# First-layer GNN schedule reworked: degree one-hots, row normalisation, table products in alternating PSUM banks, and the first aggregation tile

A Trainium2 kernel in raw Bass, reviewed for correctness before it was run.

## The reference

~~~python
import numpy as np
import jax
import jax.numpy as jnp
def _softmax(x, axis=-1):
    return jax.nn.softmax(x, axis=axis)
def _gelu(x):
    return jax.nn.gelu(x, approximate=True)
def _silu(x):
    return jax.nn.silu(x)
def _sigmoid(x):
    return jax.nn.sigmoid(x)
def _layernorm(x, axis=-1, eps=1e-05):
    m = jnp.mean(x, axis=axis, keepdims=True)
    v = jnp.var(x, axis=axis, keepdims=True)
    return (x - m) / jnp.sqrt(v + eps)
def _scatter_add(tgt, idx, src, axis=0):
    return tgt.at[idx].add(src)
def _segment_sum(src, seg, n):
    return jax.ops.segment_sum(src, seg, n)
kernel_name = 'mk_gnn_ffn_d1_gnn_r32_6f23ae'
def setup_inputs(seed: int=0):
    np.random.seed(seed)
    _w = jnp.asarray
    def _rec_inputs():
        import jax
        import jax.numpy as jnp
        _gk = jax.random.key(seed)
        x = -0.0002117 + 1 * jax.random.normal(jax.random.fold_in(_gk, 1), (3125, 256), jnp.float32)
        src = jax.random.randint(jax.random.fold_in(_gk, 2), (50000,), 0, 3125, jnp.int32)
        dst = jax.random.randint(jax.random.fold_in(_gk, 3), (50000,), 0, 3125, jnp.int32)
        _o = jnp.argsort(dst, stable=True)
        src = src[_o]
        dst = dst[_o]
        edge_weight = 0.000714719 + 1.00021 * jax.random.normal(jax.random.fold_in(_gk, 12), (50000,), jnp.float32)
        return (x, src, dst, edge_weight)
    x, src, dst, edge_weight = _rec_inputs()
    def _L0_gnn_setup():
        import jax, jax.numpy as jnp
        import numpy as np
        N = 3125
        E = 100000
        D = 256
        LN_EPS = 1e-05
        def _safe(x):
            return jnp.nan_to_num(x, nan=0.0, posinf=0.0, neginf=0.0)
        def _layernorm(h, g, b):
            mu = jnp.mean(h, axis=-1, keepdims=True)
            var = jnp.mean(jnp.square(h - mu), axis=-1, keepdims=True)
            return (h - mu) * jax.lax.rsqrt(var + LN_EPS) * g + b
        def _gcn_conv(h, row, col, ew, dis, W, b):
            xw = h @ W
            norm = dis[row] * ew * dis[col]
            msg = norm[:, None] * xw[row]
            agg = jax.ops.segment_sum(msg, col, num_segments=N)
            agg = agg + (dis * dis)[:, None] * xw
            return agg + b
        key = jax.random.key(seed)
        ks = jax.random.split(key, 8)
        x = jax.random.normal(ks[0], (N, D), dtype=jnp.float32)
        edge_index = jax.random.randint(ks[1], (2, E), 0, N, dtype=jnp.int64)
        edge_weight = jax.random.normal(ks[2], (E,), dtype=jnp.float32)
        s = 1.0 / np.sqrt(D)
        W1 = jax.random.uniform(ks[3], (D, D), jnp.float32, -s, s)
        W2 = jax.random.uniform(ks[4], (D, D), jnp.float32, -s, s)
        b1 = jax.random.uniform(ks[5], (D,), jnp.float32, -s, s)
        b2 = jax.random.uniform(ks[6], (D,), jnp.float32, -s, s)
        ln_g1 = jnp.ones((D,), jnp.float32)
        ln_b1 = jnp.zeros((D,), jnp.float32)
        ln_g2 = jnp.ones((D,), jnp.float32)
        ln_b2 = jnp.zeros((D,), jnp.float32)
        return dict(x=x, edge_index=edge_index, edge_weight=edge_weight, W1=W1, b1=b1, ln_g1=ln_g1, ln_b1=ln_b1, W2=W2, b2=b2, ln_g2=ln_g2, ln_b2=ln_b2)
    _L0_gnn_all = _L0_gnn_setup()
    _L0_gnn_in = {k: v for k, v in _L0_gnn_all.items() if k in ('W1', 'b1', 'ln_g1', 'ln_b1', 'W2', 'b2', 'ln_g2', 'ln_b2')}
    del _L0_gnn_all
    def _L0_ffn_setup():
        import jax, jax.numpy as jnp
        import numpy as np
        B, S, H, F, E, K = (8, 128, 256, 512, 16, 2)
        EPS = 1e-05
        key = jax.random.key(seed)
        ks = jax.random.split(key, 9)
        sc = 0.02
        return {'x': jax.random.normal(ks[0], (B, S, H), dtype=jnp.float32), 'gate_w': jax.random.normal(ks[1], (H, E), dtype=jnp.float32) * sc, 'gate_b': jnp.zeros((E,), dtype=jnp.float32), 'w1': jax.random.normal(ks[2], (E, H, F), dtype=jnp.float32) * sc, 'b1': jnp.zeros((E, F), dtype=jnp.float32), 'w2': jax.random.normal(ks[3], (E, F, H), dtype=jnp.float32) * sc, 'b2': jnp.zeros((E, H), dtype=jnp.float32), 'gamma': jnp.ones((H,), dtype=jnp.float32), 'beta': jnp.zeros((H,), dtype=jnp.float32)}
    _L0_ffn_all = _L0_ffn_setup()
    _L0_ffn_in = {k: v for k, v in _L0_ffn_all.items() if k in ('gate_w', 'gate_b', 'w1', 'b1', 'w2', 'b2', 'gamma', 'beta')}
    del _L0_ffn_all
    return {'x': x, 'src': src, 'dst': dst, 'edge_weight': edge_weight, 'L0_gnn_W1': _L0_gnn_in['W1'], 'L0_gnn_b1': _L0_gnn_in['b1'], 'L0_gnn_ln_g1': _L0_gnn_in['ln_g1'], 'L0_gnn_ln_b1': _L0_gnn_in['ln_b1'], 'L0_gnn_W2': _L0_gnn_in['W2'], 'L0_gnn_b2': _L0_gnn_in['b2'], 'L0_gnn_ln_g2': _L0_gnn_in['ln_g2'], 'L0_gnn_ln_b2': _L0_gnn_in['ln_b2'], 'L0_ffn_gate_w': _L0_ffn_in['gate_w'], 'L0_ffn_gate_b': _L0_ffn_in['gate_b'], 'L0_ffn_w1': _L0_ffn_in['w1'], 'L0_ffn_b1': _L0_ffn_in['b1'], 'L0_ffn_w2': _L0_ffn_in['w2'], 'L0_ffn_b2': _L0_ffn_in['b2'], 'L0_ffn_gamma': _L0_ffn_in['gamma'], 'L0_ffn_beta': _L0_ffn_in['beta']}
def reference(x, src, dst, edge_weight, L0_gnn_W1, L0_gnn_b1, L0_gnn_ln_g1, L0_gnn_ln_b1, L0_gnn_W2, L0_gnn_b2, L0_gnn_ln_g2, L0_gnn_ln_b2, L0_ffn_gate_w, L0_ffn_gate_b, L0_ffn_w1, L0_ffn_b1, L0_ffn_w2, L0_ffn_b2, L0_ffn_gamma, L0_ffn_beta):
    import jax
    import jax.numpy as jnp
    def _L0_gnn_ref(x, edge_index, edge_weight, W1, b1, ln_g1, ln_b1, W2, b2, ln_g2, ln_b2):
        import jax, jax.numpy as jnp
        import numpy as np
        N = 3125
        E = 100000
        D = 256
        LN_EPS = 1e-05
        def _safe(x):
            return jnp.nan_to_num(x, nan=0.0, posinf=0.0, neginf=0.0)
        def _layernorm(h, g, b):
            mu = jnp.mean(h, axis=-1, keepdims=True)
            var = jnp.mean(jnp.square(h - mu), axis=-1, keepdims=True)
            return (h - mu) * jax.lax.rsqrt(var + LN_EPS) * g + b
        def _gcn_conv(h, row, col, ew, dis, W, b):
            xw = h @ W
            norm = dis[row] * ew * dis[col]
            msg = norm[:, None] * xw[row]
            agg = jax.ops.segment_sum(msg, col, num_segments=N)
            agg = agg + (dis * dis)[:, None] * xw
            return agg + b
        row, col = (edge_index[0], edge_index[1])
        h = _safe(x)
        ew = jnp.clip(jnp.abs(_safe(edge_weight.reshape(-1))), 1e-06, None)
        deg = jax.ops.segment_sum(ew, col, num_segments=N) + 1.0
        dis = jax.lax.rsqrt(deg)
        for W, b, g, be in ((W1, b1, ln_g1, ln_b1), (W2, b2, ln_g2, ln_b2)):
            h_res = h
            h = _gcn_conv(h, row, col, ew, dis, W, b)
            h = _safe(h)
            h = _safe(_layernorm(h, g, be))
            h = jax.nn.relu(h)
            h = _safe(h)
            h = _safe(h + h_res)
        return h
    def _L0_ffn_ref(x, gate_w, gate_b, w1, b1, w2, b2, gamma, beta):
        import jax, jax.numpy as jnp
        import numpy as np
        B, S, H, F, E, K = (8, 128, 256, 512, 16, 2)
        EPS = 1e-05
        gate_logits = x @ gate_w + gate_b
        topk_vals, topk_idx = jax.lax.top_k(gate_logits, K)
        topk_w = jax.nn.softmax(topk_vals, axis=-1)
        h = jax.nn.relu(jnp.einsum('bsh,ehf->bsef', x, w1) + b1)
        expert_out = jnp.einsum('bsef,efh->bseh', h, w2) + b2
        sel = jnp.take_along_axis(expert_out, topk_idx[:, :, :, None], axis=2)
        moe = jnp.sum(topk_w[..., None] * sel, axis=2)
        y = x + moe
        mu = jnp.mean(y, axis=-1, keepdims=True)
        var = jnp.var(y, axis=-1, keepdims=True)
        return (y - mu) / jnp.sqrt(var + EPS) * gamma + beta
    edge_index = jnp.stack([src, dst])
    x = x + _L0_gnn_ref(_layernorm(x, axis=-1), edge_index, edge_weight, L0_gnn_W1, L0_gnn_b1, L0_gnn_ln_g1, L0_gnn_ln_b1, L0_gnn_W2, L0_gnn_b2, L0_gnn_ln_g2, L0_gnn_ln_b2)
    x = x + _L0_ffn_ref(_layernorm(x, axis=-1)[None], L0_ffn_gate_w, L0_ffn_gate_b, L0_ffn_w1, L0_ffn_b1, L0_ffn_w2, L0_ffn_b2, L0_ffn_gamma, L0_ffn_beta)[0]
    return x
_drawn_inputs = setup_inputs
def setup_inputs(seed=0):
    import zlib
    import numpy as np
    out = dict(_drawn_inputs(seed))
    spreads = {'L0_gnn_ln_g1': (1.0, 0.2),
     'L0_gnn_ln_b1': (0.0, 0.1),
     'L0_gnn_ln_g2': (1.0, 0.2),
     'L0_gnn_ln_b2': (0.0, 0.1),
     'L0_ffn_gate_b': (0.0, 0.388),
     'L0_ffn_b1': (0.0, 0.8),
     'L0_ffn_b2': (0.0, 0.356),
     'L0_ffn_gamma': (1.0, 0.2),
     'L0_ffn_beta': (0.0, 0.1)}
    factors = {'L0_ffn_w1': 3.011}
    for name, (base, spread) in spreads.items():
        noise = np.random.default_rng([zlib.crc32(name.encode()), seed]).standard_normal(out[name].shape)
        drawn = base * np.exp(spread * noise) if base else spread * noise
        out[name] = jnp.asarray(drawn.astype(out[name].dtype))
    for name, factor in factors.items():
        out[name] = (out[name] * factor).astype(out[name].dtype)
    return out
~~~

## The kernel before

This version passed the check below.

Parts that the change does not touch are left out, as marked.

~~~python
from contextlib import ExitStack
import concourse.bass as bass
from concourse import mybir
F32 = mybir.dt.float32
F16 = mybir.dt.float16
BF16 = mybir.dt.bfloat16
I32 = mybir.dt.int32
U32 = mybir.dt.uint32
U16 = mybir.dt.uint16
ALU = mybir.AluOpType
ACT = mybir.ActivationFunctionType
AX_X = mybir.AxisListType.X
P = 128
N, D, E = 3125, 256, 50000
EXPERTS, F = 16, 512
EPS = 1e-5
KD, KF = D // P, F // P
NT = -(-N // P)
LAST = N - (NT - 1) * P
SBE = 2 * P
SFULL = E // SBE
SREST = E - SFULL * SBE
SBS = SFULL + 1
SC = -(-SBS // P)
SH = P // 2
SG = -(-SBS // SH)
COLS = SG * P
PAIRED = SBS // 2
CH = 4
CHUNKS = SBS // CH
VT = -(-(N + SFULL) // P)
VSIZE = NT * P * P
ARING, MRING, DRING, DG = 3, 3, 3, 8
KBANKS, ACT_BANK = 2, 2
CONSTS, LIMIT_CONSTS, LATE_CONSTS = 5, 8, 9 + 4 + 3 + 7
PAD_DST, MID, BIG = 3400, 1600.0, 3.0e38
PAIRS = -(-NT // 2)
DEG_COLS = [g * P + half * SH + c for g in range(SG) for half in range(2) for c in range(0, min(SH, SBS - g * SH), DG)]
HOT_FIRST, HOT_STEP = 4, 3
HOT_LAST = HOT_FIRST + (3 * len(DEG_COLS) - 1) // HOT_STEP
LOWS = -(-NT * P // 512)
LOW_CHUNK = 8
P_MEAN, P_SHIFT, P_DEG = 9, 22, HOT_LAST + 4
T_APPLY, APPLY_STEP, T_TAB, TAB_STEP, T_DEG = 46, 4, 88, 2, 2 * P_DEG
T_SCALE = max(2 * P_DEG + 6, T_TAB + TAB_STEP * NT + 2)
T_TILE, TILE_STEP = T_SCALE + 4, 2
P_GUARD = T_APPLY // 2 + 2
ACT_PAIRS = tuple(range(20, 54, 2)) + tuple(range(56, PAIRED - 1, 4))
DVE_PAIRS = tuple(p for p in range(PAIRED) if p not in ACT_PAIRS)
SIDE, PART_OPS, PART_SPAN = 6, 24, 13
SECONDS = 16 * (CH * ((CHUNKS + 1) // 2) - 1)
def by_act(p):
    return p in ACT_PAIRS
def part_pair(g, j):
    return 4 + (g - 1) * PART_SPAN + j // 2 + (j >= SIDE)
def hot_pair(i):
    return HOT_FIRST + (3 * i + 2) // HOT_STEP
BANKS, BANK = 8, 512
GROUPS = (1, 2, 3, 4, 5, 5, 5)
XRING, DIAGS, OWN_DIAGS = 3, 12, 4
BLOCKS = (2 * N + EXPERTS * (P - 1)) // P
REGION = NT * P
ROWTILES = EXPERTS * NT + BLOCKS
WGROUP = 4
IDS = 12
TURN = 4
FIXED = 4
DYN = BLOCKS - FIXED
RARE = 6
HALVED, HALF_TILES = (23, 24, 25), 13
UPS_IN_TIME, UPS_LATE, DOWNS_LATE = (12, 13, 14, 15, 6, 7, 8, 9, 10, 11), (5,), (5, 6, 12)
IDS_FIRST = 10
PARTS, SPLIT_LAYERS = 3, 2
def place_of_expert(e):
    return (e + TURN) % EXPERTS
def program(nc, x, src, dst, edge_weight, gw1, gb1, gg1, gn1, gw2, gb2, gg2, gn2,
            gate_w, gate_b, ew1, eb1, ew2, eb2, gamma, beta, out):
    adj = nc.dram_tensor("weights_by_cell", (VT * VSIZE, 1), F32, kind="Internal").ap()
    x2_dram = nc.dram_tensor("normalised_rows", (NT * P, D), F32, kind="Internal").ap()
    home = nc.dram_tensor("token_and_home_of_slot", (ROWTILES * P, 2), I32, kind="Internal").ap()
    planes = nc.dram_tensor("expert_rows_by_token", (2 * REGION + ROWTILES * P, D), F32, kind="Internal").ap()
    with ExitStack() as outer:
        def sem(name):
            return outer.enter_context(nc.semaphore(name))
        def keep(name, shape, dt=F32):
            return outer.enter_context(nc.sbuf_tensor(name, shape, dt))
# ... lines 87 to 102 left out
        ps = outer.enter_context(nc.psum_tensor("ps", [P, BANKS * BANK], F32))
# ... lines 104 to 117 left out
def gnn(nc, sem, g):
# ... lines 119 to 128 left out
    with ExitStack() as ctx:
        def sb(name, shape, dt=F32):
            return ctx.enter_context(nc.sbuf_tensor(name, shape, dt))
        RSIZE, TSIZE = ARING * (VSIZE // P), NT * D
        ring = w1[:, 0:RSIZE].rearrange("p (a f) -> p a f", a=ARING)
        second_rows = w1[:, RSIZE:RSIZE + TSIZE].rearrange("p (n d) -> p n d", d=D)
        low = w2[:, 0:NT * P + 1]
# ... lines 136 to 145 left out
        HALF = VSIZE // P // 2
# ... lines 147 to 192 left out
        deg = sb("deg", [P, NT])
        dis = sb("dis", [P, NT])
        ones_f = sb("ones_f", [P, 1])
        stats = sb("stats", [P, 2, 6])
# ... lines 197 to 202 left out
        v_of = sb("v_of", [P, VT])
        wmat = sb("wmat", [P, 2, KD, D])
        vec = sb("vec", [P, 6, D])
        beta = sb("beta_b", [P, D])
        ht = sb("ht", [P, 2, KD, P])
        ov = layer[:, 0:2 * D].rearrange("p (k d) -> p k d", k=2)
        ov_parts = layer[:, 0:PARTS * D].bitcast(BF16).rearrange("p (k c d) -> p k c d", k=2, c=PARTS)
# ... lines 210 to 236 left out
        blank_ready, picked_dst, late_consts, x_sums, x_mean = (
            sem(n) for n in ("blank_ready", "picked_dst", "late_consts", "x_sums", "x_mean"))
        blanked = [sem(f"blanked{k}") for k in range(2)]
        v = sem("vector_chain")
        ends_ready, weights_ready, turned_w, cols_ready, part_ready = (
            sem(n) for n in ("ends_ready", "weights_ready", "turned_w", "cols_ready", "part_ready"))
        limits_in, limits_ps, limits_ready = sem("limits_in"), sem("limits_ps"), sem("limits_ready")
        keyrow_act = sem("keyrow_act")
        keyrow_ps, same_ready, same_by_act, apart, wsum_ps, w_ready = (
            sem(n) for n in ("keyrow_ps", "same_ready", "same_by_act", "apart", "wsum_ps", "w_ready"))
        hot_ready, hot_used, deg_ready, dis_ready = (
            sem(n) for n in ("hot_ready", "hot_used", "deg_ready", "dis_ready"))
        roots_ready, shift_ready, applied, marked, h_ready = (
            sem(n) for n in ("roots_ready", "shift_ready", "applied", "marked", "h_ready"))
        passed_ready, low_ps, low_ready = sem("passed_ready"), sem("low_ps"), sem("low_ready")
        turned, ht_ready, prod_ps, prod_read = sem("turned"), sem("ht_ready"), sem("prod_ps"), sem("prod_read")
        tab_ready = [sem(f"tab_ready{q}") for q in range(2)]
        firsts = [sem(f"firsts{k}") for k in range(2)]
        seconds = [sem(f"seconds{k}") for k in range(2)]
        cells_blank, half_in, x1_kept = sem("cells_blank"), sem("half_in"), sem("x1_kept")
        loaded = [sem(f"loaded{k}") for k in range(ARING)]
        ov_high, ov_left, ov_mid = sem("ov_high"), sem("ov_left"), sem("ov_mid")
        ov_ps, ov_ready, fold_ready, combined, agg_read = (
            sem(n) for n in ("ov_ps", "ov_ready", "fold_ready", "folded", "agg_read"))
        y_made, y_marked, var_y, std_y, z_made, z_marked, z_ready = (
            sem(n) for n in ("y_made", "y_marked", "var_y", "std_y", "z_made", "z_marked", "z_ready"))
        xt_in = [sem(f"xt_in{k}") for k in range(2)]
        xt_used, var_x, std_x = sem("xt_used"), sem("var_x"), sem("std_x")
        unplaced_out, x2_ready, x2_turned, x2t_ready, logit_ps, logit_read = (
            sem(n) for n in ("unplaced_out", "x2_ready", "x2_turned", "x2t_ready", "logit_ps", "logit_read"))
        chosen, rank_ps, rank_read, slot_ready, total_ps = (
            sem(n) for n in ("chosen", "rank_ps", "rank_read", "slot_ready", "total_ps"))
        routing = sem("routing")
        def order(k):
            return (0, k) if k < VT else (1, 2 * VT - 1 - k)
        def place_of(k):
            return order(k)[1] % ARING if k < VT + ARING else place_of(k - ARING)
        def loads_of(k):
            return sum(place_of(j) == place_of(k) for j in range(k + 1) if not VT <= j < VT + ARING)
        def in_parts(k):
            return order(k)[0] < SPLIT_LAYERS
        def ov_bank(k):
            return bank(k % 2 if k else 6, 0, D)
        def done_at(q, vt):
            if q:
                return [vt] if vt < NT else []
            if vt < 2:
                return []
            return [vt - 2] if vt < VT - 1 else list(range(vt - 2, NT))
        with nc.Block(no_gpsimd_drain=True) as block:
            @block.sync
            def _(sp):
                full = (SG - 1) * SH
                sp.dma_start(e_int[0:SH, 0, :], dst[0:SH * SBE].rearrange("(s e) -> s e", e=SBE)).then_inc(edges_first, 16)
                for half in range(2):
                    sp.dma_start(e_w[half * SH:(half + 1) * SH, 0, :],
                                 edge_weight[0:SH * SBE].rearrange("(s h q) -> h s q", h=2, q=P)[half]).then_inc(weights_first, 16)
                sp.dma_start(e_int[0:SH, 1:SG - 1, :], dst[SH * SBE:full * SBE].rearrange("(g s e) -> s g e", s=SH, e=SBE)).then_inc(edges_in, 16)
                for half in range(2):
# ... lines 296 to 306 left out
                for t in range(VT):
# ... lines 308 to 311 left out
                    if t == 3:
                        for k, a in enumerate((g["gw1"], g["gw2"])):
                            sp.dma_start(wmat[:, k, :, :], a.rearrange("(k p) d -> p k d", p=P)).then_inc(small_in, 16)
                        for k, name in enumerate(("gb1", "gg1", "gn1", "gb2", "gg2", "gn2")):
                            sp.dma_start(vec[:, k, :],
# ... lines 317 to 329 left out
                for k in range(2 * VT):
# ... lines 331 to 339 left out
                    if k >= ARING:
                        sp.wait_ge(ov_ps, k - ARING + 1)
                    cells = adj[t * VSIZE:(t + 1) * VSIZE, :].rearrange("(p f) a -> p (f a)", p=P)
                    if k in HALVED:
                        cut = HALF_TILES * P
                        sp.wait_ge(loaded[place_of(k - 1)], 16 * loads_of(k - 1))
                        sp.dma_start(ring[:, place_of(k), 0:cut], cells[:, 0:cut]).then_inc(half_in, 16)
                        sp.dma_start(ring[:, place_of(k), cut:], cells[:, cut:]).then_inc(loaded[place_of(k)], 16)
                    else:
                        sp.dma_start(ring[:, place_of(k), :], cells).then_inc(loaded[place_of(k)], 16)
                    if VT + 4 <= k < VT + 9:
                        load_down(sp, k - VT - 4)
# ... lines 352 to 355 left out
                    for at in (3, 2, 1):
                        if k == 58 - 8 * at:
                            sp.wait_ge(fold_ready, 53 - 8 * at)
                            load_down(sp, at - TURN + EXPERTS)
                sp.wait_ge(ov_ps, 2 * VT - 2)
                for e in (3, 4):
                    load_up(sp, e)
                sp.wait_ge(ov_ps, 2 * VT - 1)
                for e in range(3):
                    load_up(sp, e)
                sp.wait_ge(ov_ps, 2 * VT)
                sp.wait_ge(agg_read, 2 * NT - 1)
                for e in UPS_IN_TIME:
# ... lines 369 to 492 left out
            def _(dve):
# ... lines 494 to 506 left out
                def part(g, j):
# ... lines 508 to 528 left out
                    elif j == 5:
                        dve.tensor_scalar(ew, ew, 1e-6, None, ALU.max).then_inc(weights_ready, 1)
                    elif j == 6:
                        dve.wait_ge(turned_w, g + 1)
# ... lines 533 to 671 left out
                for p in range(2, PAIRED):
# ... lines 673 to 685 left out
                    if p == P_DEG:
                        dve.wait_ge(hot_used, len(DEG_COLS))
                        dve.tensor_reduce(deg[:, :], bank(6, 0, 3 * NT).rearrange("p (c n) -> p n c", c=3), AX_X, ALU.add).then_inc(deg_ready, 1)
                        link(dve.memset(xt, 0.0))
                    if p == P_DEG + 2:
                        dve.wait_ge(roots_ready, 2)
                        dve.reciprocal(dis[:, :], dis[:, :]).then_inc(dis_ready, 1)
                weigh(CHUNKS - 1)
                dve.wait_ge(low_ready, LOWS)
# ... lines 695 to 711 left out
                def finish_tile(q, d, i, nxt, r_seat=None):
                    bias, gain, shift = (vec[:, 3 * q + k, :] for k in range(3))
                    dve.tensor_tensor(u, bank(2 + i % 3, 0, D), tab[q][:, d, :], ALU.add).then_inc(agg_read, 1)
                    dve.wait_ge(agg_read, i + 1)
                    dve.scalar_tensor_tensor(y, u, dis[:, d:d + 1], bias, ALU.mult, ALU.add).then_inc(y_made, 1)
                    if nxt is not None:
                        folding(nxt)
# ... lines 719 to 731 left out
                    to = z if q else h[:, d, :]
                    dve.scalar_tensor_tensor(to, y, 0.0, h[:, d, :], ALU.max, ALU.add).then_inc(z_made, 1)
                    dve.wait_ge(z_marked, i + 1)
                    dve.copy_predicated(to, mark[:, 1, 0:D].bitcast(I32), zeros[:, 0:D]).then_inc(z_ready, 1)
# ... lines 736 to 752 left out
                def choose(r, nxt=None):
# ... lines 754 to 760 left out
                    if nxt is not None:
                        take_rest(nxt)
                    link(dve.tensor_scalar(which[:, :], top_at[:, 0:2], EXPERTS - 1.0, None, ALU.min))
                    if nxt is not None:
                        take_low(nxt)
# ... lines 766 to 787 left out
                for k in range(2 * VT):
                    q, t = order(k)
                    nxt = k + 1 if k + 1 < 2 * VT else None
                    if not (q == 1 and done_at(1, order(k - 1)[1]) and i - NT >= 2):
                        take_rest(k)
                        take_low(k)
# ... lines 794 to 813 left out
            def _(act):
# ... lines 815 to 838 left out
                for t in range(NT):
                    act.activation(h[:, t, :], xin[:, t, :], ACT.Copy, accum_out=x_tot[:, t:t + 1]).then_inc(x_sums, 1)
                act.wait_ge(x_mean, 1)
                act.wait_ge(x_sums, NT)
                for t in range(NT):
                    act.activation(h[:, t, :], xin[:, t, :], ACT.Square, bias=x_off[:, t:t + 1], accum_out=x_tot[:, t:t + 1]).then_inc(x_sums, 1)
                act.wait_ge(x_sums, 2 * NT)
                act.activation(rstd[:, :], x_tot[:, :], ACT.Sqrt, bias=eps[:, 0:1], scale=1.0 / D).then_inc(roots_ready, 1)
                act.wait_ge(cols_ready, 1)
                def take_turned(i):
                    act.wait_ge(turned, i + 1)
                    if i >= 2:
                        act.wait_ge(prod_ps, i - 1)
                    act.activation(ht[:, i % 2, :, :].rearrange("p c q -> p (c q)"), bank(7, 0, D),
                                   ACT.Copy).then_inc(ht_ready, 1)
                def take_product(i):
                    q, t = divmod(i, NT)
                    act.wait_ge(prod_ps, i + 1)
                    if q == 0:
                        act.activation(tab[0][:, t, :], bank(3, 0, D), ACT.Copy).then_inc(prod_read, 1)
                    else:
                        act.activation(tab[1][:, t, :], bank(6, 0, D), ACT.Copy,
                                       scale=dis[:, t:t + 1]).then_inc(tab_ready[1], 1)
                def act_compare(p):
                    a = ACT_PAIRS.index(p)
                    act.wait_ge(part_ready, 2 * p // SH + 1)
                    act.wait_ge(keyrow_act, a + 1)
                    if a:
                        act.wait_ge(same_by_act, a)
                    for k in range(2):
                        for half in range(2):
                            c = col(2 * p + k, half)
                            act.activation(key_gap[:, k, half, :], bank(ACT_BANK, k * SBE, (k + 1) * SBE), ACT.Abs,
                                           bias=key[:, c:c + 1], scale=-1.0).then_inc(apart, 1)
                    act.wait_ge(apart, 4 * (a + 1))
                    if a:
                        act.wait_ge(wsum_ps, 2 * ACT_PAIRS[a - 1] + 2)
                    act.activation(same[:, MRING, :, :, :].rearrange("p s h q -> p (s h q)"),
                                   key_gap.rearrange("p s h q -> p (s h q)"), ACT.Relu, bias=ones_f[:, 0:1], scale=-1.0).then_inc(same_by_act, 1)
                for s in range(SBS):
                    if s == 2 * ACT_PAIRS[0] - 5:
                        act_compare(ACT_PAIRS[0])
                    if s % 2 == 1 and by_act(s // 2) and s // 2 != ACT_PAIRS[-1]:
                        act_compare(ACT_PAIRS[ACT_PAIRS.index(s // 2) + 1])
                    if s == T_DEG:
                        act.wait_ge(deg_ready, 1)
                        act.activation(dis[:, :], deg[:, :], ACT.Sqrt, bias=ones_f[:, 0:1]).then_inc(roots_ready, 1)
                    if s >= T_APPLY and (s - T_APPLY) % APPLY_STEP == 0 and (s - T_APPLY) // APPLY_STEP < PAIRS:
                        k = (s - T_APPLY) // APPLY_STEP
                        w = min(2, NT - 2 * k) * D
                        if k == 0:
                            act.wait_ge(shift_ready, 1)
                        for t in range(2 * k, min(NT, 2 * k + 2)):
                            act.activation(h[:, t, :], xin[:, t, :], ACT.Identity, bias=shift0[:, t:t + 1],
                                           scale=rstd[:, t:t + 1]).then_inc(applied, 1)
                        act.wait_ge(applied, min(NT, 2 * k + 2))
                        if k >= 2:
                            act.wait_ge(h_ready, k - 1)
                        act.activation(mark[:, k % 2, 0:w], h[:, 2 * k:2 * k + w // D, :].rearrange("p n d -> p (n d)"),
                                       ACT.Identity, bias=zeros[:, 0:1], scale=0.0).then_inc(marked, 1)
                    if s >= T_TAB and (s - T_TAB) % TAB_STEP == 0 and (s - T_TAB) // TAB_STEP <= NT:
                        t = (s - T_TAB) // TAB_STEP
                        if t < NT:
                            take_turned(t)
                        if t > 0:
                            take_product(t - 1)
                    if s >= T_SCALE:
                        if s == T_SCALE:
                            act.wait_ge(dis_ready, 1)
                            act.wait_ge(prod_read, NT)
                        for t in range(s - T_SCALE, min(NT, s + 1 - T_SCALE)):
                            act.activation(tab[0][:, t, :], tab[0][:, t, :], ACT.Copy, scale=dis[:, t:t + 1]).then_inc(tab_ready[0], 1)
                def take_out(k):
                    act.wait_ge(ov_ps, k + 1)
                    if k >= 2:
                        act.wait_ge(combined, k - 1)
                    if in_parts(k):
                        act.activation(ov_parts[:, k % 2, 0, :], ov_bank(k), ACT.Copy).then_inc(ov_high, 1)
                        act.wait_ge(ov_left, k + 1)
                        act.activation(ov_parts[:, k % 2, 1, :], ov_rest, ACT.Copy).then_inc(ov_mid, 1)
                    else:
                        act.activation(ov[:, k % 2, :], ov_bank(k), ACT.Copy).then_inc(ov_ready, 1)
                def marks(q, d, i):
                    act.wait_ge(y_made, i + 1)
                    act.activation(mark[:, 0, 0:D], y, ACT.Identity, bias=zeros[:, 0:1], scale=0.0).then_inc(y_marked, 1)
                    act.wait_ge(var_y, i + 1)
                    act.activation(small[:, 0, 2:3], small[:, 0, 1:2], ACT.Sqrt, bias=eps[:, 0:1]).then_inc(std_y, 1)
                    act.wait_ge(z_made, i + 1)
                    act.activation(mark[:, 1, 0:D], z if q else h[:, d, :], ACT.Identity, bias=zeros[:, 0:1],
                                   scale=0.0).then_inc(z_marked, 1)
                    if q == 1:
                        r = i - NT
# ... lines 931 to 940 left out
                def take_x2(r):
# ... lines 942 to 944 left out
                    if r >= 2:
                        act.wait_ge(logit_ps, r - 1)
                    act.activation(ht[:, r % 2, :, :].rearrange("p c q -> p (c q)"), bank(7, 0, D), ACT.Copy).then_inc(x2t_ready, 1)
                    act.dma_start(x2_dram[d * P:d * P + m, :], x2[0:m, r % XRING, :]).then_inc(x2_out[r % XRING], 16)
                act.wait_ge(h_ready, PAIRS)
# ... lines 950 to 953 left out
                for k in range(2 * VT):
                    q, t = order(k)
                    take_out(k)
                    if 3 <= t < VT and q == 0:
                        take_turned(NT + t - 3)
                        if t == 3:
# ... lines 960 to 973 left out
            def _(pe):
# ... lines 975 to 1010 left out
                def weigh(s):
                    k, j = divmod(s, CH)
                    if j == 0 and k >= 2:
                        pe.wait_ge(w_ready, k - 1)
                    p = s // 2
# ... lines 1016 to 1023 left out
                def degrees(i):
                    pe.wait_ge(hot_ready, i + 1)
                    for k in range(DG):
                        mm = pe.matmul(bank(6, 0, 3 * NT), hot[:, i % DRING, :, k],
                                       hot_w[:, i % DRING, :, :, k].rearrange("p a b -> p (a b)"),
                                       start=(i == 0 and k == 0), stop=(i == len(DEG_COLS) - 1 and k == DG - 1))
                    mm.then_inc(hot_used, 1)
                def turn(i):
                    q, t = divmod(i, NT)
                    if q:
                        pe.wait_ge(z_ready, t + 1)
                    else:
                        pe.wait_ge(h_ready, t // 2 + 1)
                    if i >= 1:
                        pe.wait_ge(ht_ready, i)
                    for c in range(KD):
                        a = c * P
                        mm = pe.transpose(bank(7, a, a + P), h[:, t, c * P:(c + 1) * P], ident[:, :])
                    mm.then_inc(turned, 1)
                def product(i):
                    q, t = divmod(i, NT)
                    pe.wait_ge(ht_ready, i + 1)
                    if 1 <= i <= NT:
                        pe.wait_ge(prod_read, i)
                    if i > NT:
                        pe.wait_ge(tab_ready[1], i - NT)
                    for c in range(KD):
                        mm = pe.matmul(bank(6 if q else 3, 0, D), ht[:, i % 2, c, :], wmat[:, q, c, :],
                                       start=(c == 0), stop=(c == KD - 1))
                    mm.then_inc(prod_ps, 1)
                def limits():
                    pe.wait_ge(late_consts, LIMIT_CONSTS)
                    pe.wait_ge(limits_in, 1)
                    for c in range(SC):
                        pe.matmul(bank(6, 0, VT), ones[:, :], begun[:, c, :], start=(c == 0), stop=(c == SC - 1))
                    for c in range(SC):
                        w = P // CH
                        mm = pe.matmul(bank(6, BANK // 2 + c * w, BANK // 2 + (c + 1) * w), chunk_hi[:, c:c + 1].to_broadcast([P, P]), chunk_sel[:, :],
                                       start=True, stop=True)
                    mm.then_inc(limits_ps, 1)
                pe.wait_ge(consts, CONSTS)
                turn_part(0)
                for d in range(KBANKS):
                    key_rows(DVE_PAIRS[d], d, keyrow_ps)
                pe.wait_ge(cols_ready, 1)
                for s in range(SBS):
# ... lines 1070 to 1081 left out
                    if s % CH == CH - 1:
                        k = s // CH - LOW_CHUNK
                        if 0 <= k < LOWS:
                            pe.wait_ge(passed_ready, 1)
                            if k > 0:
                                pe.wait_ge(low_ready, k)
                            w = min(BANK, NT * P - k * BANK)
                            for c in range(SC):
                                mm = pe.matmul(bank(3, 0, w), ones[:, :], passed[:, c, k * BANK:k * BANK + w], start=(c == 0), stop=(c == SC - 1))
                            mm.then_inc(low_ps, 1)
                    if s >= T_TAB and (s - T_TAB) % TAB_STEP == 0 and (s - T_TAB) // TAB_STEP <= NT:
                        t = (s - T_TAB) // TAB_STEP
                        if t == 0:
                            pe.wait_ge(small_in, 16 * 11)
                            pe.wait_ge(low_ready, LOWS)
                            pe.wait_ge(part_ready, SG)
                        if t < NT:
                            turn(t)
                        if t > 0:
                            product(t - 1)
                    if s >= T_TILE and (s - T_TILE) % TILE_STEP == 0 and (s - T_TILE) // TILE_STEP < NT:
                        n = (s - T_TILE) // TILE_STEP
                        if n == 0:
                            pe.wait_ge(deg_ready, 1)
                            pe.wait_ge(loaded[place_of(0)], 16)
                        pe.wait_ge(tab_ready[0], n + 1)
                        mm = pe.matmul(bank(6, 0, D), ring[:, place_of(0), n * P:(n + 1) * P], tab[0][:, n, :],
                                       start=(n == 0), stop=(n == NT - 1))
                        if n == NT - 1:
                            mm.then_inc(ov_ps, 1)
                def combine(k):
                    q, t = order(k)
                    lo, hi = max(t - 2, 0), min(t, NT - 1)
                    pe.wait_ge(fold_ready, k + 1)
                    pe.wait_ge(ov_ready, k + 1)
                    for d in range(lo, hi + 1):
                        i = NT + NT - 1 - d if q else d
                        begins = t == min(d + 2, VT - 1) if q else t == d
                        ends = t == d if q else t == min(d + 2, VT - 1)
                        if begins and i >= 3:
                            pe.wait_ge(agg_read, i - 2)
                        cols = slice((d - lo) * P, (d - lo + 1) * P)
                        if in_parts(k):
                            for c in range(PARTS):
                                mm = pe.matmul(bank(2 + i % 3, 0, D), fold_bits[:, k % 2, cols], ov_parts[:, k % 2, c, :],
                                               start=begins and c == 0, stop=ends and c == PARTS - 1)
                        else:
                            mm = pe.matmul(bank(2 + i % 3, 0, D), fold[:, k % 2, cols], ov[:, k % 2, :], start=begins, stop=ends)
                    mm.then_inc(combined, 1)
                def turn_x2(r):
                    pe.wait_ge(x2_ready, r + 1)
                    pe.wait_ge(x2t_ready, r) if r else pe.wait_ge(ht_ready, 2 * NT)
                    for c in range(KD):
                        mm = pe.transpose(bank(7, c * P, (c + 1) * P), x2[:, r % XRING, c * P:(c + 1) * P], ident[:, :])
                    mm.then_inc(x2_turned, 1)
                def gate(r):
# ... lines 1138 to 1140 left out
                    for c in range(KD):
                        mm = pe.matmul(bank(6, 0, EXPERTS), ht[:, r % 2, c, :], gwt[:, c, :], start=(c == 0), stop=(c == KD - 1))
                    mm.then_inc(logit_ps, 1)
                def count(r):
# ... lines 1145 to 1150 left out
                for k in range(1, 2 * VT):
# ... lines 1152 to 1154 left out
                    else:
                        pe.wait_ge(loaded[place_of(k)], 16 * loads_of(k))
                    if k >= 2:
                        pe.wait_ge(ov_ready, k - 1)
                    for s in range(NT):
                        if k in HALVED and s == HALF_TILES:
                            pe.wait_ge(loaded[place_of(k)], 16 * loads_of(k))
                        if s == (8 if order(k - 1)[0] else 7):
                            combine(k - 1)
                        if q == 0 and t >= 4:
                            if s == 8:
                                turn(NT + t - 4)
                            if s == 12:
                                product(NT + t - 4)
                        if k == VT:
# ... lines 1170 to 1173 left out
                            if s >= NT - 2:
                                turn(NT + s)
                                product(NT + s)
                            pe.wait_ge(tab_ready[1], s + 1)
                        if k >= VT + 4 and s == 10:
                            count(k - VT - 4)
                        if k >= VT + 3:
                            if s == 7:
                                turn_x2(k - VT - 3)
                            if s == 12:
                                gate(k - VT - 3)
                        mm = pe.matmul(bank(k % 2, 0, D), ring[:, place_of(k), s * P:(s + 1) * P], tab[q][:, s, :],
                                       start=(s == 0), stop=(s == NT - 1))
                    mm.then_inc(ov_ps, 1)
                turn_x2(NT - 2)
                combine(2 * VT - 1)
# ... lines 1190 to 1197 left out
def experts(nc, sem, g):
# ... lines 1199 to 1204 left out
    ps_slot, ps_a, ps_b, ps_c, ps_d = g["ps_slot"], g["ps_a"], g["ps_b"], g["ps_c"], g["ps_d"]
    ring, LAG = 6, 5
    usual = BLOCKS - RARE
    assert usual % 2 == 0 and usual > FIXED + ring
# ... lines 1209 to 1212 left out
    with ExitStack() as ctx:
        def sb(name, shape, dt=F32):
            return ctx.enter_context(nc.sbuf_tensor(name, shape, dt))
        with ExitStack() as inner:
            def sbi(name, shape, dt=F32):
                return inner.enter_context(nc.sbuf_tensor(name, shape, dt))
# ... lines 1219 to 1255 left out
            with nc.Block(no_gpsimd_drain=True) as block:
                @block.gpsimd
                def _(pool):
# ... lines 1259 to 1265 left out
                    def fetch(b):
                        if b >= ring:
                            pool.wait_ge(x_turned, b - ring + 1)
                            pool.wait_ge(x_added, b - ring + 1)
                        pool.wait_ge(ids_in[b % IDS], 16 * (b // IDS + 1))
                        pool.indirect_dma_start(
                            xb[:, b % ring, :], None, x2_dram[0:N, :],
                            bass.IndirectOffsetOnAxis(ap=ids[:, b % IDS, 0:1].bitcast(U32), axis=0)).then_inc(xb_in[b % ring], 16)
                    def send(b):
                        pool.wait_ge(y_ready, b + 3)
# ... lines 1276 to 1326 left out
                def _(pe):
# ... lines 1328 to 1366 left out
                    def load_expert(b):
# ... lines 1368 to 1371 left out
                        if b >= FIXED:
                            pe.reg_load(regs[b % ring:b % ring + 1], w_off[0:1, b - FIXED:b - FIXED + 1])
                    def turned(b):
                        turn_x(b, b % ring, b // ring + 1)
                    def block_of_rows(b, last):
# ... lines 1377 to 1395 left out
                def _(act):
# ... lines 1397 to 1400 left out
                    act.wait_ge(b1_ps, 1)
                    act.activation(b1t[:, :], pb, ACT.Copy).then_inc(b1_ready, 1)
                    act.wait_ge(ids_in[FIXED - 1], 16)
                    load_b2(act, 0, FIXED, b2_in)
                    act.dma_start(gam[:, :], gamma.rearrange("(a d) -> a d", a=1).to_broadcast([P, D])).then_inc(gb_in, 16)
                    regs = [act.alloc_register(f"expert_a{k}") for k in range(2)]
                    def stage(k):
                        e = act.snap(regs[k], min_val=0, max_val=EXPERTS - 1)
                        act.activation(w1s[:, k, :, :].rearrange("p c f -> p (c f)"), w1[:, bass.ds(e * (KD * F), KD * F)],
                                       ACT.Copy).then_inc(w1_ready, 1)
                    def copy_x(b, s):
                        act.wait_ge(x_turned, b + 1)
                        act.activation(xt[:, s, :, :].rearrange("p c q -> p (c q)"), px[s], ACT.Copy).then_inc(xt_ready, 1)
                    def next_block(b):
                        if b == FIXED:
# ... lines 1416 to 1444 left out
                def _(dve):
# ... lines 1446 to 1483 left out
                    def add_x(b, s, e):
                        if b >= 2:
                            dve.wait_ge(y_out[s], 16 * (b // 2))
                        dve.wait_ge(xb_in[b % ring], 16 * (b // ring + 1))
                        if b == FIXED:
                            dve.wait_ge(b2_rest, 32)
                        bias = b2b[:, e * D:(e + 1) * D] if type(e) is int else b2b[:, bass.ds(e * D, D)]
                        dve.tensor_tensor(yb[:, s, :], xb[:, b % ring, :], bias, ALU.add).then_inc(x_added, 1)
                    def add_out(b, s):
                        dve.wait_ge(x_added, b + 1)
# ... lines 1494 to 1523 left out
def combine(nc, sem, g, sb, diag, gam, gb_in, diag_ready):
# ... lines 1525 to 1527 left out
    TMPS = 4
# ... lines 1529 to 1544 left out
    with nc.Block() as block:
# ... lines 1546 to 1573 left out
        def _(act):
            for t in range(NT + 2):
# ... lines 1576 to 1584 left out
                if t >= 2:
                    p = t - 2
                    act.wait_ge(y_used, p + 1)
                    act.activation(res[:, p, :], tmp[:, p % TMPS, :], ACT.Copy, scale=rstd[:, p % TMPS:p % TMPS + 1]).then_inc(scaled, 1)
        @block.gpsimd
        def _(pool):
# ... lines 1591 to 1611 left out
_INS = ["x", "src", "dst", "edge_weight", "L0_gnn_W1", "L0_gnn_b1", "L0_gnn_ln_g1", "L0_gnn_ln_b1", "L0_gnn_W2",
        "L0_gnn_b2", "L0_gnn_ln_g2", "L0_gnn_ln_b2", "L0_ffn_gate_w", "L0_ffn_gate_b", "L0_ffn_w1", "L0_ffn_b1",
        "L0_ffn_w2", "L0_ffn_b2", "L0_ffn_gamma", "L0_ffn_beta"]
def kernel(**inputs):
# ... lines 1616 to 1621 left out
    for name in _INS:
        a = _np.ascontiguousarray(inputs[name])
        arrays[f"in_{name}_dram"] = a
        args.append(nc.dram_tensor(f"in_{name}_dram", a.shape, _mybir.dt.from_np(a.dtype), kind="ExternalInput").ap())
    args.append(nc.dram_tensor("out_0_dram", (N, D), _mybir.dt.float32, kind="ExternalOutput").ap())
# ... lines 1627 to 1630 left out
~~~

## The change

The degree sums are brought forward so that `dis` is known before the first-layer table is built. Each product `h @ W1` can then be scaled by `dis` as the Scalar engine takes it out of PSUM, which removes the separate in-place scaling pass and the `prod_read` semaphore. First-layer products alternate between banks 3 and 6, so one can be computed while the previous one is read. Table building is spread over the edge-weighing loop at one tile per four steps, and the first aggregation tile moves behind that loop.

~~~diff
--- before.py
+++ after.py
@@ -35,16 +35,14 @@
 CONSTS, LIMIT_CONSTS, LATE_CONSTS = 5, 8, 9 + 4 + 3 + 7
 PAD_DST, MID, BIG = 3400, 1600.0, 3.0e38
 PAIRS = -(-NT // 2)
 DEG_COLS = [g * P + half * SH + c for g in range(SG) for half in range(2) for c in range(0, min(SH, SBS - g * SH), DG)]
-HOT_FIRST, HOT_STEP = 4, 3
+HOT_FIRST, HOT_STEP = 4, 5
 HOT_LAST = HOT_FIRST + (3 * len(DEG_COLS) - 1) // HOT_STEP
 LOWS = -(-NT * P // 512)
 LOW_CHUNK = 8
 P_MEAN, P_SHIFT, P_DEG = 9, 22, HOT_LAST + 4
-T_APPLY, APPLY_STEP, T_TAB, TAB_STEP, T_DEG = 46, 4, 88, 2, 2 * P_DEG
-T_SCALE = max(2 * P_DEG + 6, T_TAB + TAB_STEP * NT + 2)
-T_TILE, TILE_STEP = T_SCALE + 4, 2
+T_APPLY, APPLY_STEP, T_TAB, TAB_STEP, T_DEG = 34, 4, 90, 4, 2 * P_DEG
 P_GUARD = T_APPLY // 2 + 2
 ACT_PAIRS = tuple(range(20, 54, 2)) + tuple(range(56, PAIRED - 1, 4))
 DVE_PAIRS = tuple(p for p in range(PAIRED) if p not in ACT_PAIRS)
 SIDE, PART_OPS, PART_SPAN = 6, 24, 13
@@ -248,9 +246,9 @@
             sem(n) for n in ("hot_ready", "hot_used", "deg_ready", "dis_ready"))
         roots_ready, shift_ready, applied, marked, h_ready = (
             sem(n) for n in ("roots_ready", "shift_ready", "applied", "marked", "h_ready"))
         passed_ready, low_ps, low_ready = sem("passed_ready"), sem("low_ps"), sem("low_ready")
-        turned, ht_ready, prod_ps, prod_read = sem("turned"), sem("ht_ready"), sem("prod_ps"), sem("prod_read")
+        turned, ht_ready, prod_ps = sem("turned"), sem("ht_ready"), sem("prod_ps")
         tab_ready = [sem(f"tab_ready{q}") for q in range(2)]
         firsts = [sem(f"firsts{k}") for k in range(2)]
         seconds = [sem(f"seconds{k}") for k in range(2)]
         cells_blank, half_in, x1_kept = sem("cells_blank"), sem("half_in"), sem("x1_kept")
@@ -276,8 +274,10 @@
         def in_parts(k):
             return order(k)[0] < SPLIT_LAYERS
         def ov_bank(k):
             return bank(k % 2 if k else 6, 0, D)
+        def product_bank(i):
+            return bank(6 if i >= NT or i % 2 else 3, 0, D)
         def done_at(q, vt):
             if q:
                 return [vt] if vt < NT else []
             if vt < 2:
@@ -853,13 +853,10 @@
                                    ACT.Copy).then_inc(ht_ready, 1)
                 def take_product(i):
                     q, t = divmod(i, NT)
                     act.wait_ge(prod_ps, i + 1)
-                    if q == 0:
-                        act.activation(tab[0][:, t, :], bank(3, 0, D), ACT.Copy).then_inc(prod_read, 1)
-                    else:
-                        act.activation(tab[1][:, t, :], bank(6, 0, D), ACT.Copy,
-                                       scale=dis[:, t:t + 1]).then_inc(tab_ready[1], 1)
+                    act.activation(tab[q][:, t, :], product_bank(i), ACT.Copy,
+                                   scale=dis[:, t:t + 1]).then_inc(tab_ready[q], 1)
                 def act_compare(p):
                     a = ACT_PAIRS.index(p)
                     act.wait_ge(part_ready, 2 * p // SH + 1)
                     act.wait_ge(keyrow_act, a + 1)
@@ -897,18 +894,14 @@
                         act.activation(mark[:, k % 2, 0:w], h[:, 2 * k:2 * k + w // D, :].rearrange("p n d -> p (n d)"),
                                        ACT.Identity, bias=zeros[:, 0:1], scale=0.0).then_inc(marked, 1)
                     if s >= T_TAB and (s - T_TAB) % TAB_STEP == 0 and (s - T_TAB) // TAB_STEP <= NT:
                         t = (s - T_TAB) // TAB_STEP
+                        if t == 0:
+                            act.wait_ge(dis_ready, 1)
                         if t < NT:
                             take_turned(t)
                         if t > 0:
                             take_product(t - 1)
-                    if s >= T_SCALE:
-                        if s == T_SCALE:
-                            act.wait_ge(dis_ready, 1)
-                            act.wait_ge(prod_read, NT)
-                        for t in range(s - T_SCALE, min(NT, s + 1 - T_SCALE)):
-                            act.activation(tab[0][:, t, :], tab[0][:, t, :], ACT.Copy, scale=dis[:, t:t + 1]).then_inc(tab_ready[0], 1)
                 def take_out(k):
                     act.wait_ge(ov_ps, k + 1)
                     if k >= 2:
                         act.wait_ge(combined, k - 1)
@@ -1042,14 +1035,14 @@
                     mm.then_inc(turned, 1)
                 def product(i):
                     q, t = divmod(i, NT)
                     pe.wait_ge(ht_ready, i + 1)
-                    if 1 <= i <= NT:
-                        pe.wait_ge(prod_read, i)
+                    if 2 <= i < NT:
+                        pe.wait_ge(tab_ready[0], i - 1)
                     if i > NT:
                         pe.wait_ge(tab_ready[1], i - NT)
                     for c in range(KD):
-                        mm = pe.matmul(bank(6 if q else 3, 0, D), ht[:, i % 2, c, :], wmat[:, q, c, :],
+                        mm = pe.matmul(product_bank(i), ht[:, i % 2, c, :], wmat[:, q, c, :],
                                        start=(c == 0), stop=(c == KD - 1))
                     mm.then_inc(prod_ps, 1)
                 def limits():
                     pe.wait_ge(late_consts, LIMIT_CONSTS)
@@ -1094,22 +1087,19 @@
                         if t == 0:
                             pe.wait_ge(small_in, 16 * 11)
                             pe.wait_ge(low_ready, LOWS)
                             pe.wait_ge(part_ready, SG)
+                            pe.wait_ge(deg_ready, 1)
                         if t < NT:
                             turn(t)
                         if t > 0:
                             product(t - 1)
-                    if s >= T_TILE and (s - T_TILE) % TILE_STEP == 0 and (s - T_TILE) // TILE_STEP < NT:
-                        n = (s - T_TILE) // TILE_STEP
-                        if n == 0:
-                            pe.wait_ge(deg_ready, 1)
-                            pe.wait_ge(loaded[place_of(0)], 16)
-                        pe.wait_ge(tab_ready[0], n + 1)
-                        mm = pe.matmul(bank(6, 0, D), ring[:, place_of(0), n * P:(n + 1) * P], tab[0][:, n, :],
-                                       start=(n == 0), stop=(n == NT - 1))
-                        if n == NT - 1:
-                            mm.then_inc(ov_ps, 1)
+                pe.wait_ge(loaded[place_of(0)], 16)
+                for n in range(NT):
+                    pe.wait_ge(tab_ready[0], n + 1)
+                    mm = pe.matmul(bank(6, 0, D), ring[:, place_of(0), n * P:(n + 1) * P], tab[0][:, n, :],
+                                   start=(n == 0), stop=(n == NT - 1))
+                mm.then_inc(ov_ps, 1)
                 def combine(k):
                     q, t = order(k)
                     lo, hi = max(t - 2, 0), min(t, NT - 1)
                     pe.wait_ge(fold_ready, k + 1)
~~~

## The check

The check is the build for the chip, then a run in the instruction-level simulator with its race detector on. The run must end, and the outputs must be finite and agree with the reference within bounds. The ways it can end:

A. it passes
B. a data race: two accesses to the same memory (SBUF, PSUM or DRAM) that nothing orders, a PSUM bank conflict among them
C. a semaphore race: a wait that different increments can meet, or an increment or clear that is not ordered with a wait and can change what the wait sees
D. deadlock or hang: instructions wait on each other for ever, whether the build finds the cycle, the simulator stops, or the run times out
E. NaN or inf turns up in an output or on the way
F. wrong values: finite, but they differ from the reference by more than the check allows
G. a read of memory that was never written or still holds another tile's data, or an access out of bounds
H. the build refuses the kernel: no space, an operand or instruction that the hardware rules do not allow, or a check of the builder such as low-precision accumulation
I. the chip stops the program with an error

## The review, before the run

Constants after the change:
- `NT`=25, `SBS`=196, `PAIRED`=98, `PAIRS`=13, and `DEG_COLS` has 50 entries.
- `HOT_LAST` = 4+149//5 = 33, so `P_DEG` = 37 (was 57) and `T_DEG` = 74 (was 114).
- `T_APPLY` = 34, so `P_GUARD` = 34//2+2 = 19 (was 25). `P_SHIFT` stays 22.

**1. Normalisation handshake (least trusted).** At s=34 the Scalar engine executes `act.wait_ge(shift_ready, 1)` before it applies or marks anything. `P_SHIFT` sits in one tuple with `P_DEG`, which the Vector loop compares with `p`, so the shift is evidently made at Vector pair 22. `P_GUARD` is the Vector pair that repairs `h` from `mark`. It must wait for `marked` and then raises `h_ready`.

Before the change the order was shift at 22, guard at 25. Now the guard comes at 19 and the shift at 22. Vector at 19 waits for `marked`, Scalar waits for `shift_ready`, and `shift_ready` lies behind Vector's own wait. That is a cycle. The guard and shift bodies are not shown, but the derived constants leave little room.

The same stall holds back `act_compare(20)`, now behind the wait because it runs at s=35. Any Vector wait before the shift that needs pair 20's sums would close a second cycle.

**2. Degree one-hots against the column parts.** `part_pair(g, j)` finishes groups 1, 2 and 3 at pairs 17, 30 and 43. Operation m of the one-hots falls at pair 4+m//5.
- Group 1 (i=16, m=48) starts at pair 13.
- Group 2 (m=96) starts at pair 23.
- Group 3 (m=144..149) runs at pairs 32–33.

At step 3 these were pairs 20, 36 and 52, all after their parts. Group 3's wait for transposed weights, `dve.wait_ge(turned_w, g + 1)` at j=6, is at pair 34, after its one-hots. If the one-hots wait for `part_ready`, Vector waits on itself at pair 13. If not, they read columns not yet written. `P_DEG`=37 also waits for all 50 `hot_used` before part 3 ends at 43.

**3. PSUM bank 6 at the tail.** Product 23 is odd, so it goes to bank 6. `product(24)` waits only for `tab_ready[0] >= 23`, which covers reads of products 0..22. The aggregation then starts in bank 6 after `loaded[place_of(0)]` and `tab_ready[0] >= 1`.

Scalar reads product 23 at s=186, after its last compare (pair 96, at s=185) and after `ht_ready` 25. No visible semaphore carries that read to PE before the n=0 matmul. This needs a wait for at least 24 before n=0, and it is a data race if the run gets that far.

**Checked and found safe.**
- Table trips: s=90..190 in steps of 4 gives t=0..25, inside 196 steps. 25 products give 25 `tab_ready[0]` increments.
- Alternating banks inside the loop: product i waits for `tab_ready[0] >= i-1`, so product i-2, which used the same bank, has been read.
- Degrees in bank 6 against products: the new `pe.wait_ge(deg_ready, 1)` covers it.
- Bank 3 against the low sums: the `low_ready` wait remains.
- `ht` reuse: `take_turned` still waits for `prod_ps >= i-1`.
- `dis` on the Scalar side: `dis_ready` is waited for at s=90. Its root is issued at s=74, earlier in Scalar's order.
- `product(25)` in bank 6: `ht_ready` 26 follows `take_out(0)` in Scalar order, and that take-out waits for `ov_left`.
- Numerics: scaling on the copy out of PSUM gives the same fp32 product as scaling the stored copy.

The stall at pair 19 precedes the bank-6 hazard by most of the loop. An early one-hot fault at pair 13 would also be a self-wait if it is guarded by `part_ready`. A hang is therefore the likeliest first failure, with the race next.

Chances: A 4%, B 14%, C 1%, D 65%, E 5%, F 3%, G 6%, H 1%, I 1%.

Forecast: D.

## The result

The version read memory that it had not written, or went out of bounds.

~~~text
RuntimeError: Attempt to read data for sbuf tensor w2 (id: 21) accessed memory that's uninitialized
~~~

## The repair

A later version passed the same check. Against the failing version:

~~~diff
--- before.py
+++ after.py
@@ -30,33 +30,33 @@
 CHUNKS = SBS // CH
 VT = -(-(N + SFULL) // P)
 VSIZE = NT * P * P
 ARING, MRING, DRING, DG = 3, 3, 3, 8
 KBANKS, ACT_BANK = 2, 2
 CONSTS, LIMIT_CONSTS, LATE_CONSTS = 5, 8, 9 + 4 + 3 + 7
 PAD_DST, MID, BIG = 3400, 1600.0, 3.0e38
 PAIRS = -(-NT // 2)
 DEG_COLS = [g * P + half * SH + c for g in range(SG) for half in range(2) for c in range(0, min(SH, SBS - g * SH), DG)]
-HOT_FIRST, HOT_STEP = 4, 5
+HOT_FIRST, HOT_STEP = 4, 4
 HOT_LAST = HOT_FIRST + (3 * len(DEG_COLS) - 1) // HOT_STEP
 LOWS = -(-NT * P // 512)
 LOW_CHUNK = 8
 P_MEAN, P_SHIFT, P_DEG = 9, 22, HOT_LAST + 4
-T_APPLY, APPLY_STEP, T_TAB, TAB_STEP, T_DEG = 34, 4, 90, 4, 2 * P_DEG
+T_APPLY, APPLY_STEP, T_TAB, TAB_STEP, T_DEG = 46, 4, 2 * P_DEG + 6, 3, 2 * P_DEG
 P_GUARD = T_APPLY // 2 + 2
 ACT_PAIRS = tuple(range(20, 54, 2)) + tuple(range(56, PAIRED - 1, 4))
 DVE_PAIRS = tuple(p for p in range(PAIRED) if p not in ACT_PAIRS)
-SIDE, PART_OPS, PART_SPAN = 6, 24, 13
+SIDE, PART_OPS, PART_SPAN = 6, 24, 10
 SECONDS = 16 * (CH * ((CHUNKS + 1) // 2) - 1)
 def by_act(p):
     return p in ACT_PAIRS
 def part_pair(g, j):
-    return 4 + (g - 1) * PART_SPAN + j // 2 + (j >= SIDE)
+    return 4 + (g - 1) * PART_SPAN + j // 3 + (j >= SIDE)
 def hot_pair(i):
     return HOT_FIRST + (3 * i + 2) // HOT_STEP
 BANKS, BANK = 8, 512
 GROUPS = (1, 2, 3, 4, 5, 5, 5)
 XRING, DIAGS, OWN_DIAGS = 3, 12, 4
 BLOCKS = (2 * N + EXPERTS * (P - 1)) // P
 REGION = NT * P
 ROWTILES = EXPERTS * NT + BLOCKS
 WGROUP = 4
~~~

## Which parts matter

Each of these was run through the same check:

- the repair without its part at lines 48 to 48 (from `SIDE, PART_OPS, PART_SPAN = 6, 24, 13`) of the failing version: passed the check
- the repair without its part at lines 44 to 44 (from `T_APPLY, APPLY_STEP, T_TAB, TAB_STEP, T_DEG = 34, 4, 90, 4, 2 * P_DEG`) of the failing version: deadlocked ("DeadlockException: Deadlock detected! / simulate(): machine quiescent with 47 timeline(s) still parked — deadlock: /   core 0 I-131: parked on SemWait { wait: SyncWait { sync_type: semaphore, id: 151, ant_name: Some("low_ready"), wait_mode: sem_ge_imm, wait_value: Some(7), wait_reg: None }, receive_overhead_ns: 0 }")
- only the part of the repair at lines 39 to 39 (from `HOT_FIRST, HOT_STEP = 4, 5`) of the failing version: read memory that it had not written, or went out of bounds, as before
- only the part of the repair at lines 44 to 44 (from `T_APPLY, APPLY_STEP, T_TAB, TAB_STEP, T_DEG = 34, 4, 90, 4, 2 * P_DEG`) of the failing version: read memory that it had not written, or went out of bounds, as before
- only the part of the repair at lines 48 to 48 (from `SIDE, PART_OPS, PART_SPAN = 6, 24, 13`) of the failing version: read memory that it had not written, or went out of bounds, as before
- only the part of the repair at lines 53 to 53 (from `return 4 + (g - 1) * PART_SPAN + j // 2 + (j >= SIDE)`) of the failing version: read memory that it had not written, or went out of bounds, as before

## Why

The fault is in the pacing of the degree one-hots. `HOT_STEP` went from 3 to 5, so they are issued sooner, while the steps that build the edge columns kept their old pace. Both are placed by constants: `part_pair(g, j)` gives the pair at which step j of column group g runs, and `hot_pair(i)`, by its `3 * i + 2`, appears to give the pair of the last of one-hot i's three operations.

`DEG_COLS` has 16 entries for each of groups 0, 1 and 2 and two for group 3. Group 1 therefore starts at i=16, group 2 at 32 and group 3 at 48. The last step but one of a group is j=23, since the steps run up to `PART_OPS`, 24; the last, j=24, falls one pair later. Below are the pair of step j=23 and the `hot_pair` of the group's first one-hot, for groups 1, 2 and 3. With `HOT_STEP` 5 the first operation of that one-hot falls at pairs 13, 23 and 32; with 3 or 4 it falls at the pair listed.

| Version | parts end | one-hots begin | Run |
|---|---|---|---|
| before | 16, 29, 42 | 20, 36, 52 | passed |
| failing | 16, 29, 42 | 14, 23, 33 | uninitialised read |
| only line 39 | 16, 29, 42 | 16, 28, 40 | same |
| only line 48 | 16, 26, 36 | 14, 23, 33 | same |
| only line 53 | 12, 25, 38 | 14, 23, 33 | same |
| full repair | 12, 22, 32 | 16, 28, 40 | passed |
| repair without line 48 | 12, 25, 38 | 16, 28, 40 | passed |

Every version run in which a group's one-hots begin before its parts end dies on the read. Of those that keep the order, three pass and the repair without line 44 deadlocks, perhaps before groups 2 and 3 are reached. Line 44 alone leaves the failing row unchanged, and that run fails the same way. In the failing version group 3's one-hots, at pair 33 by `hot_pair`, do not even follow step j=6 of that group, which falls at pair 34 and still waits for `turned_w`.

The tool names `w2`, a buffer that the first stage reuses as scratch (`low = w2[:, 0:NT * P + 1]`). That some column data or its working space lies there is inferred, because those views are left out. That Vector issues the one-hots as well as the parts is also inferred. Which one-hot tripped the tool is not settled.

The cure is lines 39 and 53 together: `HOT_STEP` 4 slows the one-hots, and `j // 3` speeds the parts. Each alone still fails. By the table the parts again precede the one-hots, so this looks like a real cure; the code that would show what orders the writes and reads is left out. `PART_SPAN` 10 only adds margin, as the run without it passed.

Line 44 does not touch this read but removes a second fault. Without it the run deadlocks, with a wait on `low_ready` for 7 parked. A possible cycle follows from `T_APPLY` 34, which puts `P_GUARD` at 19, before `P_SHIFT` at 22. Scalar at s=34 waits for `shift_ready`. On Vector the guard at pair 19 precedes the shift at pair 22. If the guard waits for Scalar's `marked`, Vector never reaches the shift that Scalar waits for. The run with only line 53 does not fit this easily: it too had `P_GUARD` 19, yet by the table its first overtaking is at pair 23, past the guard. Either Vector passed pair 19 there, and the cycle is another one, or the true ends and starts lie a pair or so off the table. The code left out would settle it.

That run also kept `T_TAB` at 90, which then equals 2 × `P_DEG` with `P_DEG` 45, so it does not separate the two settings. A stall before all seven low sums, whose last matmul PE issues at s=59, speaks for `T_APPLY`.

The alternating product banks and the scaling on the copy from PSUM are unchanged in the version that passed, so they did not cause this failure.

## On a chip

If the stall tied to line 44 did not hang the kernel first, the harm would be real: one-hots built from unwritten columns would put whatever bytes the buffer held into the degree sums, and through `dis` into every table row. Nothing shown states what SBUF then holds or that a chip would report it, so silent wrong values are an inference.

## The review in hindsight

The review named the cause and chose another letter. Section 2 computed that the one-hots overtake the parts of groups 1, 2 and 3 and said: "If not, they read columns not yet written." It gave that 6%.

The step that went wrong is the ranking: "The stall at pair 19 precedes the bank-6 hazard by most of the loop. An early one-hot fault at pair 13 would also be a self-wait if it is guarded by `part_ready`." Its own numbers put the one-hot fault ahead of the stall, so only the guard decided between D and G. The review left that guard open, yet its chances treated it as likely, without support in the code shown.

The shown code gives `part_ready` waits on the other engines (`act_compare`, PE at t == 0), while `hot_pair` and `part_pair` place work by constants. In the version that passed, every group's parts ended before its one-hots began (17, 30, 43 against 20, 36, 52). That margin suggested order kept by schedule alone, although the one-hot code itself is left out.

The guard and shift suspicion has support, though the exact cycle is not shown. With line 44 left as it was, the otherwise repaired kernel deadlocks, and the failing run stopped before a deadlock could show.

The bank-6 race in section 3 was reached by no run. By count, the repair moves Scalar's read of product 23 from s=186 to s=168, ahead of later compares that PE appears to need.

## What to carry to other kernels

When a step constant that paces one stream of work is changed, compute the first use and the last production for every group, not only the first, and compare them with the version that passed. Where both streams are placed by compile-time constants, the order may rest on those constants alone. Then an overtaking can show in the simulator as an uninitialised read rather than as a wait. When two faults are found, rank them by which the run would meet first, since one that stops the run can hide the other.
